# A change to a kernel

A Trainium2 kernel in raw Bass. Each change is traced through the code before it is run; then its result is given, and at the end why.

## The inputs

From the reference program:

~~~python
kernel_name = 'mk_xattn_ffn_d1_seqx_r8_d2ed59'
~~~

The reference program's inputs, by name, type and shape:

~~~text
x: float32 [8, 128, 256]
ctx_2048: float32 [8, 128, 256]
L0_xattn_Wq: float32 [256, 256]
L0_xattn_Wk: float32 [64, 256]
L0_xattn_Wv: float32 [64, 256]
L0_xattn_Wfc: float32 [256, 256]
L0_xattn_bfc: float32 [256]
L0_ffn_Wr: float32 [64, 256]
L0_ffn_router_bias: float32 [64]
L0_ffn_affinity: float32 [64, 4]
L0_ffn_te_W1: float32 [128, 256]
L0_ffn_te_b1: float32 [128]
L0_ffn_te_W2: float32 [4, 128]
L0_ffn_te_b2: float32 [4]
L0_ffn_Wg: float32 [64, 256, 64]
L0_ffn_Wu: float32 [64, 256, 64]
L0_ffn_Wd: float32 [64, 64, 256]
L0_ffn_Sg: float32 [2, 256, 256]
L0_ffn_Su: float32 [2, 256, 256]
L0_ffn_Sd: float32 [2, 256, 256]
~~~

## The kernel

This version passes the check below. Parts that the changes do not touch are left out, as marked.

~~~python
from contextlib import ExitStack
import concourse.bass as bass
# ... lines 3 to 8 stand in the diff
P = 128
B, T, D = 8, 128, 256
NC = D // P
HEADS, GROUPS = 32, 8
J = HEADS // GROUPS
HD = D // HEADS
STRIP = 32
SG = P // STRIP
NG = GROUPS // SG
E, F = 64, 64
TOPK = 4
H_SHARED = 256
N_SHARED = 2
ND = 4
TOK = B * T
HALF = TOK // 2
SHARED_UNITS = N_SHARED * H_SHARED // P
EXPERT_UNITS = E * F // P
UNITS = SHARED_UNITS + EXPERT_UNITS
EPS = 1e-5
# ... lines 29 to 34 stand in the diff
    with ExitStack() as stack:
        def sb(name, shape, dt=F32):
            return stack.enter_context(nc.sbuf_tensor(name, shape, dt))
        def sem(name):
            return stack.enter_context(nc.semaphore(name))
        bank = [stack.enter_context(nc.psum_tensor(f"bank{i}", [P, 512], F32)) for i in range(8)]
        S_ps, ST_ps, O_ps, MA, MB = bank[0:2], bank[2:4], bank[4:6], bank[6], bank[7]
        G_ps, U_ps = bank[0], bank[1]
        ACC = [bank[2:4], bank[4:6]]
        ident = sb("ident", [P, P])
        onesel_raw = sb("onesel_raw", [2 * HEADS, GROUPS * P])
        onesel = sb("onesel", [2 * HEADS, GROUPS * P], F32R)
        jmask = sb("jmask", [2 * HEADS, J])
        inv_t = sb("inv_t", [P, 2])
# ... lines 49 to 51 left out
        wr_n = sb("wr_n", [E, D])
        w1_n = sb("w1_n", [P, D])
        w2_n = sb("w2_n", [ND, P])
        aff_n = sb("aff_n", [E, ND])
        wqT = sb("wqT", [P, NC * D])
# ... lines 57 to 64 stand in the diff
        bfc_b = sb("bfc_b", [P, D])
        b1_c = sb("b1_c", [P, 1])
        b2_b = sb("b2_b", [B, ND])
        rbias_b = sb("rbias_b", [P, E])
# ... lines 69 to 80 stand in the diff
        krep = sb("krep", [P, GROUPS * STRIP], F32R)
        qT = [sb(f"qT{i}", [P, NG * J * T], F32R) for i in range(2)]
        kT = [sb(f"kT{i}", [P, NG * SG * T], F32R) for i in range(2)]
# ... lines 84 to 86 left out
        ml = sb("ml", [P, 2, HEADS, 2], F32R)
        Dm = sb("Dm", [2 * HEADS, J * T], F32R)
        Pr = [sb(f"Pr{g}", [P, J * T]) for g in range(GROUPS)]
        O_sb = [sb(f"O_sb{i}", [P, J * T]) for i in range(NG)]
# ... lines 91 to 97 stand in the diff
        h1T = sb("h1T", [P, B])
        td = sb("td", [B, ND])
        tdm = sb("tdm", [B, 1])
        tds = sb("tds", [B, 1])
        tdr = sb("tdr", [B, 1])
# ... lines 103 to 108 stand in the diff
        rep = sb("rep", [P, B, E + 8])
        sel = sb("sel", [P, B, E])
        lmax = sb("lmax", [P, B])
        ex = sb("ex", [P, B, E])
        z_all = sb("z_all", [P, B])
        z_top = sb("z_top", [P, B])
        cw = sb("cw", [P, B, E])
        cT = sb("cT", [E, TOK])
        raw = [sb(f"raw{i}", [P, 3 * D]) for i in range(2)]
        whi = [sb(f"whi{i}", [P, 3 * D], F32R) for i in range(2)]
        wlo = [sb(f"wlo{i}", [P, 3 * D], F32R) for i in range(2)]
        cb = [sb(f"cb{i}", [P, TOK]) for i in range(2)]
        sil = [sb(f"sil{i}", [P, HALF]) for i in range(2)]
        su = [sb(f"su{i}", [P, HALF]) for i in range(2)]
        hh = [sb(f"hh{i}", [P, HALF]) for i in range(2)]
        hhi = [sb(f"hhi{i}", [P, HALF], F32R) for i in range(2)]
        hlo = [sb(f"hlo{i}", [P, HALF], F32R) for i in range(2)]
        yT = sb("yT", [P, NC, TOK])
        y = sb("y", [P, B * D])
        NW = ["ident", "wq", "wkv", "onesel", "jmask", "wfc", "wr", "w1", "w2", "aff", "bfc", "b1", "b2", "rbias"]
        arrived = {n: sem(f"arrived_{n}") for n in NW}
        x_first, x_rest = sem("x_first"), sem("x_rest")
        ctx_arrived = [sem(f"ctx_arrived{i}") for i in range(2)]
        raw_in = [sem(f"raw_in{i}") for i in range(2)]
        cb_in = [sem(f"cb_in{i}") for i in range(2)]
        c_out = sem("c_out")
        y_out = sem("y_out")
# ... lines 136 to 153 stand in the diff
                return 0 <= k < B
            for n in range(FIRST_N, LOOP[0]):
                body(n, n % 2, has)
# ... lines 157 to 163 left out
        def wait(eng, s, value):
            if isinstance(value, int) and value <= 0:
                return
            eng.wait_ge(s, value)
        block = stack.enter_context(nc.Block())
        @block.sync
        def _(sp):
# ... lines 171 to 215 left out
            with sp.Fori(1, B // 2) as t:
                for i in range(2):
                    sp.wait_ge(pe_T1, 2 * t + i - 1)
                    sp.dma_start(ctx_in[i][:], ctx.rearrange("b p d -> (b p) d")[bass.ds((2 * t + i) * P, P), :])\
                      .then_inc(ctx_arrived[i], 16)
            for u in range(2, SHARED_UNITS):
                sp.wait_ge(g_wlo, u - 1)
                load_unit(u % 2, *shared(u))
# ... lines 224 to 230 stand in the diff
                load_combine(u % 2, u)
            with sp.Fori((SHARED_UNITS + 2) // 2, (UNITS) // 2) as t:
                u = 2 * t
                for i in range(2):
                    sp.wait_ge(g_wlo, u + i - 1)
# ... lines 236 to 290 left out
                u = 2 * t
                for i in range(2):
                    split(i, u + i, 24 * u + 48, True)
# ... lines 294 to 301 stand in the diff
                if has(n + 1):
                    k = n + 1
                    act.wait_ge(pe_QKT, 3 * k + 1)
                    wait(act, pe_ST, 8 * k - 8)
                    if isinstance(k, int) and k < 2:
                        act.wait_ge(g_zero, k + 1)
                    for s in range(SG):
                        last = nc.scalar.activation(
# ... lines 310 to 314 left out
                for g in range(GROUPS):
                    if has(n):
                        act.wait_ge(pe_ST, 8 * n + g + 1)
                        wait(act, pe_PV, 2 * n - 1 + g // SG)
                        nc.scalar.activation(Pr[g][:], ST_ps[g % 2][:], exp, scale=SCALE).then_inc(a_exp, 1)
                    if g == 0 and has(n - 1):
                        evac_O(n - 1, 1)
                    if g == 3 and has(n + 2):
                        k = n + 2
# ... lines 324 to 329 stand in the diff
                        nc.scalar.activation(attnT[:], MB[:, 0:D], copy).then_inc(a_attnT, 1)
                    if g == 5 and has(n + 2):
                        k = n + 2
                        act.wait_ge(pe_PJ, k + 1)
                        wait(act, pe_QKT, 3 * k)
# ... lines 335 to 341 left out
                        nc.scalar.activation(qv[:, :, 0:4:2, :],
                                             MA[:, 0:D].rearrange("p (h a d) -> p h a d", h=HEADS, a=1)
                                             .broadcast_to([P, HEADS, 2, HD]), copy).then_inc(a_qkv, 1)
                    if g == 6 and has(n):
                        evac_O(n, 0)
            def evac_O(k, G):
                act.wait_ge(pe_PV, 2 * k + G + 1)
# ... lines 349 to 362 stand in the diff
                for m in range(2):
                    s = slice(m * D, (m + 1) * D)
                    if pairs:
                        ins = nc.scalar.activation(whi[i][:, s].rearrange("p (c e f) -> p c e f", c=NC, e=2),
                                                   raw[i][:, s].rearrange("p (e c f) -> p c e f", c=NC, e=2), copy)
                    else:
                        ins = nc.scalar.activation(whi[i][:, s], raw[i][:, s], copy)
                ins.then_inc(a_whi, 1)
                wait(act, pe_D, 2 * u - 2)
                nc.scalar.activation(whi[i][:, 2 * D:], raw[i][:, 2 * D:], copy).then_inc(a_whi, 1)
            def silu(v, half):
                act.wait_ge(pe_G, v + 1)
                wait(act, v_su, v - 1)
                nc.scalar.activation(sil[half][:], G_ps[:], ACT.Silu).then_inc(a_sil, 1)
            def hidden_hi(v, half):
# ... lines 378 to 387 stand in the diff
                    silu(v, half)
                    if half == 0:
                        if u + 1 < SHARED_UNITS:
                            weights_hi(1 - u % 2, u + 1, 48 * ((u + 1) // 2 + 1), False)
# ... lines 392 to 401 stand in the diff
                u = 2 * t
                for i in range(2):
# ... lines 404 to 409 left out
            for u in range(UNITS - 2, UNITS):
                for half in range(2):
                    silu(2 * u + half, half)
                    if half == 0 and u + 1 < UNITS:
                        weights_hi(1, u + 1, 24 * (UNITS - 2) + 48, True)
                    hidden_hi(2 * u + half, half)
            act.wait_ge(pe_D, 2 * UNITS)
            for half in range(2):
# ... lines 418 to 461 stand in the diff
                                        AX_X, ALU.max).then_inc(v_max, 1)
            def normalise(k, G):
                src = (MA, MB)[G][:].rearrange("p (j s r) -> p j s r", j=J, s=SG)
                dve.wait_ge(pe_OT, 2 * k + G + 1)
                r = rec[:, G, :].rearrange("p (j s a) -> p j s a", j=J, a=1)
                nc.vector.reciprocal(r, src[:, :, :, HD:HD + 1]).then_inc(v_rec, 1)
                dve.wait_ge(v_rec, 2 * k + G + 1)
                wait(dve, pe_AT, k)
                nc.vector.tensor_tensor(attn[:, G * P:(G + 1) * P].rearrange("p (s j d) -> p j s d", s=SG, j=J),
# ... lines 471 to 476 stand in the diff
                    nc.vector.tensor_copy(qT[1 - odd][:, J * T:], MB[:]).then_inc(v_qT, 1)
# ... lines 478 to 490 stand in the diff
                        kv = krep[:].rearrange("p (g r d) -> p g r d", g=GROUPS, r=4)
                        nc.vector.tensor_tensor(kv[:, :, 2:4, :],
                                                MA[:, D:D + 64].rearrange("p (g a d) -> p g a d", g=GROUPS, a=1)
                                                .broadcast_to([P, GROUPS, 2, HD]), kv[:, :, 0:2, :].bitcast(F32), ALU.subtract)
# ... lines 495 to 507 left out
                if has(n - 1):
# ... lines 509 to 512 left out
                    row = xb_all[:, bass.ds(k * D, D)]
                    nc.vector.tensor_tensor(row, MB[:, 0:D], row, ALU.add).then_inc(v_x2, 1)
                if has(k1):
                    dve.wait_ge(pe_MT, k1 + 1)
                    wait(dve, pe_ST, 8 * k1)
                    if isinstance(k1, int) and k1 == 0:
                        dve.wait_ge(arrived["jmask"], 16)
                    nc.vector.tensor_tensor(Dm[:].rearrange("p (j t) -> p j t", j=J),
# ... lines 521 to 608 stand in the diff
                if n_cb is None:
                    wait(dve, v_hlo, v - 1)
                    nc.vector.tensor_tensor(hh[half][:], U_ps[:], sil[half][:], ALU.mult).then_inc(v_su, 1)
                    dve.wait_ge(v_su, v + 1)
                    nc.vector.engine_nop().then_inc(v_h, 1)
                else:
# ... lines 615 to 617 left out
                    nc.vector.tensor_tensor(hh[half][:], su[half][:], cb[i][:, half * HALF:(half + 1) * HALF],
                                            ALU.mult).then_inc(v_h, 1)
                dve.wait_ge(a_hhi, v + 1)
                nc.vector.tensor_tensor(hlo[half][:], hh[half][:], hhi[half][:].bitcast(F32), ALU.subtract).then_inc(v_hlo, 1)
            for v in range(2 * SHARED_UNITS):
# ... lines 623 to 629 stand in the diff
                    for half in range(2):
                        hidden(2 * (u + i) + half, half, i, 16 * (u - SHARED_UNITS) + 32)
            dve.wait_ge(pe_D, 2 * UNITS)
            for half in range(2):
                nc.vector.tensor_copy(yT[:, 1, half * HALF:(half + 1) * HALF], ACC[half][1][:]).then_inc(v_yT, 1)
# ... lines 635 to 639 left out
        def _(pe):
            mm = nc.tensor.matmul
            def turn(out_, in_):
                k = in_.shape[0]
                return nc.tensor.transpose(out_, in_, ident[0:k, 0:k])
# ... lines 645 to 659 left out
            for c in range(NC):
                last = turn(bank[2][:, NC * P + c * E:NC * P + (c + 1) * E], wr_n[:, c:D:NC])
            last.then_inc(pe_w, 1)
            for n_ in ("w1", "w2", "aff"):
                pe.wait_ge(arrived[n_], 16)
            for c in range(NC):
                turn(bank[3][:, c * P:(c + 1) * P], w1_n[:, c:D:NC])
            turn(bank[3][:, NC * P:NC * P + ND], w2_n[:])
# ... lines 668 to 674 stand in the diff
                def scores_by_query(i):
                    k, G, o = n + 1, i // J, 1 - odd
                    if i == 0:
                        pe.wait_ge(a_kT, k + 1)
                        pe.wait_ge(a_qT, k + 1)
# ... lines 680 to 683 left out
                    if i > 1:
                        pe.wait_ge(v_max, 8 * k + i - 1)
                    mm(S_ps[i % 2][:], qT[o][:, i * T:(i + 1) * T], kT[o][:, G * SG * T:(G + 1) * SG * T],
                       start=True, stop=True).then_inc(pe_S, 1)
                def scores_by_key(g):
# ... lines 689 to 694 stand in the diff
                    mm(ST_ps[g % 2][:], onesel[:, g * P:(g + 1) * P], Dm[:], start=False, stop=True).then_inc(pe_ST, 1)
                def values(k, par, G):
                    pe.wait_ge(g_V, k + 1)
                    pe.wait_ge(a_exp, 8 * k + SG * G + SG)
                    wait(pe, a_O, 2 * k - 1 + G)
                    for s in range(SG):
                        g = SG * G + s
                        last = mm(O_ps[G][rows(s), :], Vw[par][:, g * STRIP:(g + 1) * STRIP], Pr[g][:], start=True, stop=True)
# ... lines 703 to 713 left out
                if has(n + 1):
# ... lines 715 to 717 left out
                    for G in range(NG):
                        last = turn(S_ps[0][:, G * T:(G + 1) * T], krep[:, G * P:(G + 1) * P].bitcast(F32))
# ... lines 720 to 723 left out
                for g in range(GROUPS):
                    if has(n):
                        scores_by_key(g)
                    if g == 0 and has(n + 1):
                        wait(pe, v_x2, n - 1)
                        query_operand(n + 1, 1)
# ... lines 730 to 735 stand in the diff
                            pe.wait_ge(v_qT, n + 2)
                        else:
                            pe.wait_ge(v_x2, n - 1)
                        heads_by_query(n - 1, 1)
                    if g == 3 and has(n + 2):
# ... lines 741 to 744 left out
                        elif has(n + 1):
                            pe.wait_ge(v_qT, n + 2)
                        pe.wait_ge(v_xn, k + 1)
                        for c in range(NC):
                            turn(MB[:, c * T:(c + 1) * T], xn[:, c * P:(c + 1) * P])
# ... lines 750 to 755 stand in the diff
                            pe.wait_ge(a_xcT, n + 3)
                        for c in range(NC):
                            last = turn(MB[:, c * T:(c + 1) * T], attn[:, c * P:(c + 1) * P])
                        last.then_inc(pe_AT, 1)
# ... lines 760 to 766 stand in the diff
                        for c in range(NC):
                            mm(MA[:, 0:D], xcT[:, c * T:(c + 1) * T], wqT[:, c * D:(c + 1) * D], start=(c == 0), stop=(c == NC - 1))
                        for c in range(NC):
                            last = mm(MA[:, D:D + P], xcT[:, D + c * T:D + (c + 1) * T], wkvT[:, c * P:(c + 1) * P],
# ... lines 771 to 774 left out
                    if g == 7 and has(n - 1):
                        pe.wait_ge(a_attnT, n)
                        for c in range(NC):
                            last = mm(MB[:, 0:D], attnT[:, c * T:(c + 1) * T], wfcT[:, c * D:(c + 1) * D],
# ... lines 779 to 783 left out
                if has(n + 1):
                    k = n + 1
                    pe.wait_ge(v_ml, k + 1)
                    if isinstance(k, int) and k == 0:
# ... lines 788 to 806 stand in the diff
            def domains_logits():
# ... lines 808 to 827 stand in the diff
                    if b % (B // 2) == B // 2 - 1:
                        last.then_inc(pe_cT, 1)
            def product(out_, w_hi, w_lo, r_hi, r_lo, chunks, first, last_):
                n_ = 3 * len(chunks)
                i = 0
                for c in chunks:
                    for w, r in ((w_hi, r_hi), (w_hi, r_lo), (w_lo, r_hi)):
                        ins = mm(out_, w(c), r(c), start=(first and i == 0), stop=(last_ and i == n_ - 1))
                        i += 1
                return ins
            def gate_up(v, half, i):
                t = slice(half * HALF, (half + 1) * HALF)
                for m, (bank_, free, done) in enumerate(((G_ps, a_sil, pe_G), (U_ps, v_su, pe_U))):
                    wait(pe, free, v)
                    product(bank_[:], lambda c: whi[i][:, m * D + c * P:m * D + (c + 1) * P],
                            lambda c: wlo[i][:, m * D + c * P:m * D + (c + 1) * P],
                            lambda c: x2hi[:, c, t], lambda c: x2lo[:, c, t], range(NC), True, True).then_inc(done, 1)
            def down(v, half, i, first=False, last_=False):
                pe.wait_ge(v_hlo, v + 1)
                for dh in range(NC):
                    ins = product(ACC[half][dh][:], lambda c: whi[i][:, 2 * D + dh * P:2 * D + (dh + 1) * P],
# ... lines 849 to 862 stand in the diff
            def two_units(u, final=False):
                for i in range(2):
# ... lines 865 to 875 left out
            for q in range(4):
                if q >= 2:
                    pe.wait_ge(v_y, q - 1)
                for b in (2 * q, 2 * q + 1):
                    for dh in range(NC):
# ... lines 881 to 889 stand in the diff
def kernel(**inputs):
    import numpy as _np
# ... lines 892 to 896 left out
    rows = _np.arange(2 * HEADS)
# ... lines 898 to 906 left out
~~~

## The check

Each version is built for the chip and then run in the instruction-level simulator with its race detector on. The run must end, and the outputs must be finite and agree with the reference within bounds. A version can fail by a data race, a semaphore race, a deadlock, NaN or inf, wrong values, a read of memory that it has not written, or a refusal by the build. The simulator fills memory that was never written with NaN and refuses most reads of bytes that still belong to an earlier tile. The race detector takes semaphore waits and drains, with what follows from them, as order. Queue order serves between TensorE's matmuls and transposes, except in the row-tile case below; on another engine it does not order a compute instruction's write after an earlier compute instruction's read, whatever the distance. It also counts as data races, when nothing orders them, two engines on one PSUM bank and 32-partition quadrant, reads included; two matmuls from different row tiles of one tiling mode into one bank and quadrant; and two Pool instructions in which different Q7 cores both read or both write the same 16 partitions, the cores being counted from each operand's start partition. A wait on an engine's compute instruction covers its earlier compute instructions. Most reads of SBUF or PSUM bytes last written under another tensor's name are refused, padding included.

## Change 1, to the kernel above

~~~diff
--- before.py
+++ after.py
@@ -3,6 +3,7 @@
 from concourse import mybir
 F32 = mybir.dt.float32
 F32R = mybir.dt.float32r
+I32 = mybir.dt.int32
 ACT = mybir.ActivationFunctionType
 ALU = mybir.AluOpType
 AX_X = mybir.AxisListType.X
@@ -29,6 +30,15 @@
 SCALE = float(HD) ** -0.5
 GUARD = 1e-8
 FAR = 3.0e38
+GATE = ("logits without the domains' share", "domain logits", "their maximum", "domain logits less their maximum",
+        "one over the domains' sum", "half the domain shares", "shares by domain", "shares for every token",
+        "logits", "largest logit", "logits less their maximum", "logits with bias", "eight largest",
+        "four largest and fillers", "four largest struck out", "chosen", "sum of exp", "exp of the chosen",
+        "their sum", "guarded sum", "one over it", "combine weights", "combine weights by expert")
+LN_STEPS = 14
+ROOT_GUESS = float(0x5F375A86)
+def gate_step(name):
+    return GATE.index(name) + 1
 def build(nc, x, ctx, Wq, Wk, Wv, Wfc, bfc, Wr, rbias, aff, W1, b1, W2, b2, Wg, Wu, Wd, Sg, Su, Sd,
           ident_d, onesel_d, jmask_d, out):
     c_dram = nc.dram_tensor("combine_scratch", (E, TOK), F32, kind="Internal").ap()
@@ -57,8 +67,7 @@
         wfcT = sb("wfcT", [P, NC * D])
         wkvT = sb("wkvT", [P, NC * P])
         wrT = sb("wrT", [P, NC * E])
-        wrT_hi = sb("wrT_hi", [P, NC * E], F32R)
-        wrT_lo = sb("wrT_lo", [P, NC * E], F32R)
+        wrT_hl = sb("wrT_hl", [P, NC, 2, E], F32R)
         w1T = sb("w1T", [P, NC * P])
         w2T = sb("w2T", [P, ND])
         affT = sb("affT", [ND, E])
@@ -69,12 +78,13 @@
         x_all = sb("x_all", [P, B * D])
         ctx_in = [sb(f"ctx_in{i}", [P, D]) for i in range(2)]
         xb_all = sb("xb_all", [P, B * D])
-        stats = [sb(f"stats{i}", [P, B * 6]) for i in range(2)]
-        mv = [sb(f"mv{i}", [P, B * 2]) for i in range(2)]
-        var = [sb(f"var{i}", [P, B]) for i in range(2)]
-        std = [sb(f"std{i}", [P, B]) for i in range(2)]
-        rstd = [sb(f"rstd{i}", [P, B]) for i in range(2)]
-        newton = sb("newton", [P, B])
+        stats = sb("stats", [P, 2, 2, 3])
+        both = sb("both", [P, 2, 2])
+        apart = sb("apart", [P, 2])
+        mean = sb("mean", [P, 2])
+        var = sb("var", [P, 2])
+        rstd = sb("rstd", [P, 2])
+        newton = sb("newton", [P, 2])
         xn = sb("xn", [P, D])
         xcT = sb("xcT", [P, 2 * D])
         qrep = sb("qrep", [P, HEADS * STRIP], F32R)
@@ -91,7 +101,7 @@
         rec = sb("rec", [P, NG, J * SG])
         attn = sb("attn", [P, D])
         attnT = sb("attnT", [P, D])
-        x2n = [sb(f"x2n{i}", [P, D]) for i in range(2)]
+        x2n = sb("x2n", [P, D])
         x2hi = sb("x2hi", [P, NC, TOK], F32R)
         x2lo = sb("x2lo", [P, NC, TOK], F32R)
         xmT = sb("xmT", [P, NC, B])
@@ -103,6 +113,7 @@
         tdn = sb("tdn", [B, ND])
         tdT = sb("tdT", [ND, B])
         tdb = sb("tdb", [ND, B * T])
+        lg_hi = sb("lg_hi", [P, B, E])
         lg = sb("lg", [P, B, E])
         lb = sb("lb", [P, B, E + 8])
         top = sb("top", [P, B, 8])
@@ -136,18 +147,17 @@
         pe_w = sem("pe_w")
         pe_T1, pe_PJ, pe_QKT, pe_S, pe_MT, pe_ST, pe_PV, pe_OT, pe_AT, pe_FC, pe_XT = (
             sem(f"pe_{n}") for n in ("T1", "PJ", "QKT", "S", "MT", "ST", "PV", "OT", "AT", "FC", "XT"))
-        pe_h1, pe_td, pe_tdT, pe_logits, pe_cT = (sem(f"pe_{n}") for n in ("h1", "td", "tdT", "logits", "cT"))
+        pe_lg, pe_h1, pe_td, pe_tdT, pe_dom, pe_cT = (sem(f"pe_{n}") for n in ("lg", "h1", "td", "tdT", "dom", "cT"))
         pe_G, pe_U, pe_D, pe_Y = (sem(f"pe_{n}") for n in ("G", "U", "D", "Y"))
-        a_w, a_std, a_xcT, a_qkv, a_kT, a_qT, a_exp, a_O, a_attnT, a_x2hi = (
-            sem(f"a_{n}") for n in ("w", "std", "xcT", "qkv", "kT", "qT", "exp", "O", "attnT", "x2hi"))
-        a_h1, a_td, a_ex, a_sil, a_hhi, a_whi, a_yT = (sem(f"a_{n}") for n in ("h1", "td", "ex", "sil", "hhi", "whi", "yT"))
-        (v_w, v_const, v_stat, v_ln, v_ln2, v_xn, v_lo, v_qT, v_max, v_mhi, v_ml, v_D, v_rec, v_norm, v_x2,
-         v_stat2, v_x2n, v_x2lo) = (
-            sem(f"v_{n}") for n in ("w", "const", "stat", "ln", "ln2", "xn", "lo", "qT", "max", "mhi", "ml",
-                                    "D", "rec", "norm", "x2", "stat2", "x2n", "x2lo"))
+        a_w, a_xcT, a_qkv, a_kT, a_qT, a_exp, a_O, a_attnT, a_x2hi = (
+            sem(f"a_{n}") for n in ("w", "xcT", "qkv", "kT", "qT", "exp", "O", "attnT", "x2hi"))
+        a_lg, a_h1, a_td, a_ex, a_sil, a_hhi, a_whi, a_yT = (sem(f"a_{n}") for n in ("lg", "h1", "td", "ex", "sil", "hhi", "whi", "yT"))
+        (v_w, v_const, v_ln, v_xn, v_lo, v_qT, v_max, v_mhi, v_ml, v_D, v_rec, v_norm, v_x2, v_x2n, v_x2lo) = (
+            sem(f"v_{n}") for n in ("w", "const", "ln", "xn", "lo", "qT", "max", "mhi", "ml", "D", "rec", "norm",
+                                    "x2", "x2n", "x2lo"))
         v_gate, v_su, v_h, v_hlo, v_yT, v_y = (sem(f"v_{n}") for n in ("gate", "su", "h", "hlo", "yT", "y"))
         g_const, g_zero, g_xb, g_V, g_wlo = (sem(f"g_{n}") for n in ("const", "zero", "xb", "V", "wlo"))
-        FIRST_N, LAST_N = -2, B
+        FIRST_N, LAST_N = -2, B + 1
         LOOP = (2, 6)
         def iterations(eng, body):
             def has(k):
@@ -224,7 +234,7 @@
             for u in range(SHARED_UNITS, SHARED_UNITS + 2):
                 wait(sp, g_wlo, u - 1)
                 load_unit(u % 2, *experts(u))
-            sp.wait_ge(v_gate, GATE_STEPS)
+            sp.wait_ge(v_gate, gate_step("combine weights by expert"))
             sp.dma_start(c_dram, cT[:]).then_inc(c_out, 16)
             sp.wait_ge(c_out, 16)
             for u in range(SHARED_UNITS, SHARED_UNITS + 2):
@@ -294,8 +304,6 @@
         @block.scalar
         def _(act):
             copy, exp = ACT.Copy, ACT.Exp
-            act.wait_ge(v_ln, 1)
-            nc.scalar.activation(std[0][:], var[0][:], ACT.Sqrt).then_inc(a_std, 1)
             act.wait_ge(pe_w, 2)
             nc.scalar.activation(wfcT[:], bank[1][:], copy).then_inc(a_w, 1)
             def body(n, odd, has):
@@ -324,6 +332,12 @@
                         act.wait_ge(pe_T1, k + 1)
                         wait(act, pe_PJ, k)
                         nc.scalar.activation(xcT[:], MB[:], copy).then_inc(a_xcT, 1)
+                    if g == 4 and has(n - 2):
+                        k = n - 2
+                        act.wait_ge(pe_XT, k + 1)
+                        nc.scalar.activation(xmT[:, :, bass.ds(k, 1)], MA[:, D:D + NC].rearrange("p (c a) -> p c a", a=1), copy)
+                        nc.scalar.activation(x2hi[:, :, bass.ds(k * T, T)], MA[:, 0:D].rearrange("p (c t) -> p c t", c=NC),
+                                             copy).then_inc(a_x2hi, 1)
                     if g == 4 and has(n - 1):
                         act.wait_ge(pe_AT, n)
                         wait(act, pe_FC, n - 1)
@@ -349,14 +363,6 @@
                 wait(act, pe_OT, 2 * k - 1 + G)
                 nc.scalar.activation(O_sb[G][:], O_ps[G][:], copy).then_inc(a_O, 1)
             iterations(act, body)
-            act.wait_ge(v_ln2, 1)
-            nc.scalar.activation(std[1][:], var[1][:], ACT.Sqrt).then_inc(a_std, 1)
-            for k in range(B):
-                m = bank[k % 4]
-                act.wait_ge(pe_XT, k + 1)
-                nc.scalar.activation(xmT[:, :, k:k + 1], m[:, D:D + NC].rearrange("p (c a) -> p c a", a=1), copy)
-                nc.scalar.activation(x2hi[:, :, k * T:(k + 1) * T], m[:, 0:D].rearrange("p (c t) -> p c t", c=NC),
-                                     copy).then_inc(a_x2hi, 1)
             def weights_hi(i, u, n_raw, pairs):
                 act.wait_ge(raw_in[i], n_raw)
                 wait(act, pe_U, 2 * u - 2)
@@ -378,10 +384,14 @@
                 act.wait_ge(v_h, v + 1)
                 wait(act, pe_D, v - 1)
                 nc.scalar.activation(hhi[half][:], hh[half][:], copy).then_inc(a_hhi, 1)
-            weights_hi(0, 0, 48, False)
+            for i in range(2):
+                act.wait_ge(pe_lg, i + 1)
+                nc.scalar.activation(lg_hi[:, i * B // 2:(i + 1) * B // 2, :],
+                                     ACC[1][i][:].rearrange("p (b m e) -> p b m e", b=B // 2, m=2)[:, :, 0, :], copy).then_inc(a_lg, 1)
             act.wait_ge(pe_h1, 1)
             act.wait_ge(arrived["b1"], 16)
             nc.scalar.activation(h1T[:], MA[:, 0:B], ACT.Gelu, bias=b1_c[:, 0:1]).then_inc(a_h1, 1)
+            weights_hi(0, 0, 48, False)
             for u in range(SHARED_UNITS):
                 for half in range(2):
                     v = 2 * u + half
@@ -392,10 +402,10 @@
                         else:
                             weights_hi(0, u + 1, 24 * (u + 1) + 48, True)
                     if v == 1:
-                        act.wait_ge(v_gate, 3)
+                        act.wait_ge(v_gate, gate_step("domain logits less their maximum"))
                         nc.scalar.activation(td[:], td[:], exp, accum_out=tds[:, 0:1]).then_inc(a_td, 1)
-                    if v == 4:
-                        act.wait_ge(v_gate, GATE_EX)
+                    if v == 3:
+                        act.wait_ge(v_gate, gate_step("logits less their maximum"))
                         nc.scalar.activation(ex[:], ex[:], exp).then_inc(a_ex, 1)
                     hidden_hi(v, half)
             with act.Fori((SHARED_UNITS) // 2, (UNITS - 2) // 2) as t:
@@ -418,44 +428,43 @@
                 nc.scalar.activation(yT[:, 0, half * HALF:(half + 1) * HALF], ACC[half][0][:], copy).then_inc(a_yT, 1)
         @block.vector
         def _(dve):
-            nc.vector.memset(td[:], 0.0)
+            nc.vector.memset(stats[:], 1.0).then_inc(v_const, 1)
             dve.wait_ge(pe_w, 1)
             for cG in range(NC * NG):
                 nc.vector.tensor_copy(wqT[:, cG * P:(cG + 1) * P].rearrange("p (j s d) -> p j s d", j=J, s=SG),
                                       bank[0][:, cG * P:(cG + 1) * P].rearrange("p (s j d) -> p j s d", j=J, s=SG))
             dve.wait_ge(pe_w, 3)
             nc.vector.tensor_copy(wkvT[:], bank[2][:, 0:NC * P]).then_inc(v_w, 1)
-            dve.wait_ge(arrived["onesel"], 16)
-            nc.vector.tensor_copy(onesel[:], onesel_raw[:]).then_inc(v_const, 1)
-            def aggregate(i, done):
-                for b in range(B):
-                    last = nc.vector.bn_aggr(mv[i][:, 2 * b:2 * b + 2], stats[i][:, 6 * b:6 * b + 6])
-                last.then_inc(done, 1)
-                dve.wait_ge(done, B + 1)
-            def inverse_deviation(i, done):
-                v = mv[i][:].rearrange("p (b m) -> p b m", m=2)[:, :, 1]
-                nc.vector.tensor_scalar(var[i][:], v, EPS, None, ALU.add).then_inc(done, 1)
-                dve.wait_ge(a_std, i + 1)
-                nc.vector.reciprocal(rstd[i][:], std[i][:]).then_inc(done, 1)
-                dve.wait_ge(done, 2)
-                nc.vector.tensor_tensor(newton[:], rstd[i][:], rstd[i][:], ALU.mult).then_inc(done, 1)
-                dve.wait_ge(done, 3)
-                nc.vector.tensor_tensor(newton[:], newton[:], var[i][:], ALU.mult).then_inc(done, 1)
-                dve.wait_ge(done, 4)
-                nc.vector.tensor_scalar(newton[:], newton[:], -0.5, 1.5, ALU.mult, ALU.add).then_inc(done, 1)
-                dve.wait_ge(done, 5)
-                nc.vector.tensor_tensor(rstd[i][:], rstd[i][:], newton[:], ALU.mult).then_inc(done, 1)
-                dve.wait_ge(done, 6)
-            def layernorm(i, src, k, dst, done):
-                nc.vector.tensor_scalar(dst, src, mv[i][:, bass.ds(2 * k, 1)], rstd[i][:, bass.ds(k, 1)],
-                                        ALU.subtract, ALU.mult).then_inc(done, 1)
-            dve.wait_ge(x_first, 16)
-            dve.wait_ge(x_rest, 16)
-            for b in range(B):
-                nc.vector.bn_stats(stats[0][:, 6 * b:6 * b + 6], x_all[:, b * D:(b + 1) * D]).then_inc(v_stat, 1)
-            dve.wait_ge(v_stat, B)
-            aggregate(0, v_stat)
-            inverse_deviation(0, v_ln)
+            dve.wait_ge(v_const, 1)
+            def deviations(n, has):
+                done = [LN_STEPS * (n - FIRST_N)]
+                def step(ins):
+                    done[0] = done[0] + 1
+                    ins.then_inc(v_ln, 1)
+                    dve.wait_ge(v_ln, done[0])
+                for i, k, rows in ((0, n + 2, x_all), (1, n - 2, xb_all)):
+                    if has(k):
+                        dve.wait_ge(x_first if isinstance(k, int) and k == 0 else x_rest, 16)
+                        if i == 1:
+                            dve.wait_ge(v_x2, k + 1)
+                        last = nc.vector.bn_stats(stats[:, i].rearrange("p a s -> p (a s)"), rows[:, bass.ds(k * D, D)])
+                step(last)
+                nc.vector.tensor_tensor(both[:], stats[:, :, 0, 1:3], stats[:, :, 1, 1:3], ALU.add)
+                step(nc.vector.tensor_tensor(apart[:], stats[:, :, 0, 1], stats[:, :, 1, 1], ALU.subtract))
+                nc.vector.tensor_scalar(mean[:], both[:, :, 0], 0.5, None, ALU.mult)
+                nc.vector.tensor_scalar(both[:, :, 1], both[:, :, 1], 1.0 / D, EPS, ALU.mult, ALU.add)
+                step(nc.vector.scalar_tensor_tensor(out=var[:], in0=apart[:], scalar=0.25, in1=apart[:],
+                                                    op0=ALU.mult, op1=ALU.mult))
+                step(nc.vector.tensor_tensor(var[:], var[:], both[:, :, 1], ALU.add))
+                step(nc.vector.tensor_scalar(rstd[:].bitcast(I32), var[:].bitcast(I32), -0.5, ROOT_GUESS, ALU.mult, ALU.add))
+                for _ in range(3):
+                    step(nc.vector.scalar_tensor_tensor(out=newton[:], in0=rstd[:], scalar=-0.5, in1=rstd[:],
+                                                        op0=ALU.mult, op1=ALU.mult))
+                    step(nc.vector.tensor_tensor(newton[:], newton[:], var[:], ALU.mult))
+                    step(nc.vector.scalar_tensor_tensor(out=rstd[:], in0=newton[:], scalar=1.5, in1=rstd[:],
+                                                        op0=ALU.add, op1=ALU.mult))
+            def layernorm(i, src, dst, done):
+                nc.vector.tensor_scalar(dst, src, mean[:, i:i + 1], rstd[:, i:i + 1], ALU.subtract, ALU.mult).then_inc(done, 1)
             def maximum(k, par, g):
                 dve.wait_ge(pe_S, 8 * k + g + 1)
                 nc.vector.tensor_reduce(mx[par][:, J * g:J * g + J], S_ps[g % 2][:].rearrange("p (j t) -> p j t", j=J),
@@ -471,6 +480,7 @@
                                         src[:, :, :, 0:HD], r.broadcast_to([P, J, SG, HD]), ALU.mult).then_inc(v_norm, 1)
             def body(n, odd, has):
                 k1 = n + 1
+                deviations(n, has)
                 if has(k1):
                     dve.wait_ge(pe_QKT, 3 * k1 + 3)
                     wait(dve, pe_ST, 8 * k1 - 8)
@@ -478,13 +488,22 @@
                 if has(n + 2):
                     k = n + 2
                     wait(dve, pe_T1, k)
-                    layernorm(0, x_all[:, bass.ds(k * D, D)], k, xn[:], v_xn)
+                    layernorm(0, x_all[:, bass.ds(k * D, D)], xn[:], v_xn)
+                if has(n - 2):
+                    k = n - 2
+                    wait(dve, pe_XT, k)
+                    layernorm(1, xb_all[:, bass.ds(k * D, D)], x2n[:], v_x2n)
                 for g in range(GROUPS):
                     if has(k1):
                         for i in SCORES_AT[g]:
                             maximum(k1, 1 - odd, i)
                     if g in (1, 2) and has(n - 1):
                         normalise(n - 1, g - 1)
+                    if g == 4 and has(n - 2):
+                        k = n - 2
+                        dve.wait_ge(a_x2hi, k + 1)
+                        nc.vector.tensor_tensor(x2lo[:, :, bass.ds(k * T, T)], MA[:, 0:D].rearrange("p (c t) -> p c t", c=NC),
+                                                x2hi[:, :, bass.ds(k * T, T)].bitcast(F32), ALU.subtract).then_inc(v_x2lo, 1)
                     if g == 5 and has(n + 2):
                         k = n + 2
                         dve.wait_ge(a_qkv, k + 1)
@@ -521,88 +540,84 @@
                                             S_ps[1][0:2 * HEADS, 0:T].rearrange("p (a t) -> p a t", a=1).broadcast_to([2 * HEADS, J, T]),
                                             jmask[:].rearrange("p (j a) -> p j a", a=1).broadcast_to([2 * HEADS, J, T]),
                                             ALU.mult).then_inc(v_D, 1)
-                if has(n - 1):
-                    dve.wait_ge(v_x2, n)
-                    nc.vector.bn_stats(stats[1][:, bass.ds(6 * (n - 1), 6)], row).then_inc(v_stat2, 1)
                 if isinstance(n, int) and n == -2:
+                    dve.wait_ge(arrived["onesel"], 16)
+                    nc.vector.tensor_copy(onesel[:], onesel_raw[:]).then_inc(v_const, 1)
                     nc.vector.tensor_copy(wrT[:], bank[2][:, NC * P:NC * P + NC * E]).then_inc(v_w, 1)
                     dve.wait_ge(v_w, 2)
-                    nc.vector.tensor_copy(wrT_hi[:], wrT[:]).then_inc(v_w, 1)
+                    w = wrT[:].rearrange("p (c e) -> p c e", c=NC)
+                    nc.vector.tensor_copy(wrT_hl[:, :, 0, :], w).then_inc(v_w, 1)
                     dve.wait_ge(v_w, 3)
-                    nc.vector.tensor_tensor(wrT_lo[:], wrT[:], wrT_hi[:].bitcast(F32), ALU.subtract).then_inc(v_w, 1)
+                    nc.vector.tensor_tensor(wrT_hl[:, :, 1, :], w, wrT_hl[:, :, 0, :].bitcast(F32), ALU.subtract).then_inc(v_w, 1)
                     dve.wait_ge(pe_w, 4)
                     nc.vector.tensor_copy(w1T[:], bank[3][:, 0:NC * P])
                     nc.vector.tensor_copy(w2T[:], bank[3][:, NC * P:NC * P + ND])
                     nc.vector.tensor_copy(affT[:], bank[3][0:ND, NC * P + 64:NC * P + 64 + E]).then_inc(v_w, 1)
             iterations(dve, body)
-            dve.wait_ge(v_stat2, B)
-            aggregate(1, v_stat2)
-            inverse_deviation(1, v_ln2)
-            def x2_low(k):
-                dve.wait_ge(a_x2hi, k + 1)
-                t = slice(k * T, (k + 1) * T)
-                nc.vector.tensor_tensor(x2lo[:, :, t], bank[k % 4][:, 0:D].rearrange("p (c t) -> p c t", c=NC),
-                                        x2hi[:, :, t].bitcast(F32), ALU.subtract).then_inc(v_x2lo, 1)
-            for k in range(B):
-                wait(dve, pe_XT, k - 1)
-                layernorm(1, xb_all[:, k * D:(k + 1) * D], k, x2n[k % 2][:], v_x2n)
-                if k >= 1:
-                    x2_low(k - 1)
-            x2_low(B - 1)
-            steps = [0]
-            def step(ins):
-                steps[0] += 1
+            steps = []
+            def step(name, ins):
+                steps.append(name)
                 ins.then_inc(v_gate, 1)
-                dve.wait_ge(v_gate, steps[0])
+                dve.wait_ge(v_gate, gate_step(name))
+            def logits_sum():
+                for i in range(2):
+                    b = slice(i * B // 2, (i + 1) * B // 2)
+                    dve.wait_ge(a_lg, i + 1)
+                    last = nc.vector.tensor_tensor(lg[:, b, :], ACC[1][i][:].rearrange("p (b m e) -> p b m e", b=B // 2, m=2)[:, :, 1, :],
+                                                   lg_hi[:, b, :], ALU.add)
+                step("logits without the domains' share", last)
             def domains_in():
                 dve.wait_ge(pe_td, 1)
                 dve.wait_ge(arrived["b2"], 16)
-                step(nc.vector.tensor_tensor(td[:], MB[0:B, 0:ND], b2_b[:], ALU.add))
-                step(nc.vector.tensor_reduce(tdm[:], td[:], AX_X, ALU.max))
-                step(nc.vector.tensor_scalar(td[:], td[:], tdm[:, 0:1], None, ALU.subtract))
+                step("domain logits", nc.vector.tensor_tensor(td[:], MB[0:B, 0:ND], b2_b[:], ALU.add))
+                step("their maximum", nc.vector.tensor_reduce(tdm[:], td[:], AX_X, ALU.max))
+                step("domain logits less their maximum", nc.vector.tensor_scalar(td[:], td[:], tdm[:, 0:1], None, ALU.subtract))
             def domains_out():
                 dve.wait_ge(a_td, 1)
-                step(nc.vector.reciprocal(tdr[:], tds[:]))
-                step(nc.vector.tensor_scalar(tdn[:], td[:], tdr[:, 0:1], 0.5, ALU.mult, ALU.mult))
+                step("one over the domains' sum", nc.vector.reciprocal(tdr[:], tds[:]))
+                step("half the domain shares", nc.vector.tensor_scalar(tdn[:], td[:], tdr[:, 0:1], 0.5, ALU.mult, ALU.mult))
             def domains_spread():
                 dve.wait_ge(pe_tdT, 1)
-                step(nc.vector.tensor_copy(tdT[:], MA[0:ND, 0:B]))
-                step(nc.vector.tensor_copy(tdb[:].rearrange("p (b t) -> p b t", b=B),
-                                           tdT[:].rearrange("p (b a) -> p b a", a=1).broadcast_to([ND, B, T])))
+                step("shares by domain", nc.vector.tensor_copy(tdT[:], MA[0:ND, 0:B]))
+                step("shares for every token", nc.vector.tensor_copy(
+                    tdb[:].rearrange("p (b t) -> p b t", b=B), tdT[:].rearrange("p (b a) -> p b a", a=1).broadcast_to([ND, B, T])))
+            def logits_whole():
+                dve.wait_ge(pe_dom, 1)
+                dve.wait_ge(arrived["rbias"], 16)
+                step("logits", nc.vector.tensor_tensor(lg[:], MB[:].rearrange("p (b e) -> p b e", b=B), lg[:], ALU.add))
+                step("largest logit", nc.vector.tensor_reduce(lmax[:], lg[:], AX_X, ALU.max))
+                step("logits less their maximum", nc.vector.tensor_tensor(
+                    ex[:], lg[:], lmax[:].rearrange("p (b a) -> p b a", a=1).broadcast_to([P, B, E]), ALU.subtract))
             def top_experts():
-                dve.wait_ge(pe_logits, 1)
-                dve.wait_ge(arrived["rbias"], 16)
-                src = MB[:].rearrange("p (b e) -> p b e", b=B)
                 dve.wait_ge(g_const, 5)
-                nc.vector.tensor_copy(lg[:], src)
-                step(nc.vector.tensor_tensor(lb[:, :, 0:E], src,
-                                             rbias_b[:].rearrange("p (a e) -> p a e", a=1).broadcast_to([P, B, E]), ALU.add))
-                step(nc.vector.tensor_reduce(lmax[:], lg[:], AX_X, ALU.max))
-                step(nc.vector.tensor_tensor(ex[:], lg[:], lmax[:].rearrange("p (b a) -> p b a", a=1).broadcast_to([P, B, E]),
-                                             ALU.subtract))
+                step("logits with bias", nc.vector.tensor_tensor(
+                    lb[:, :, 0:E], lg[:], rbias_b[:].rearrange("p (a e) -> p a e", a=1).broadcast_to([P, B, E]), ALU.add))
                 for b in range(B):
                     ins = nc.vector.max(top[:, b, :], lb[:, b, 0:E])
-                step(ins)
-                step(nc.vector.memset(top[:, :, TOPK:8], FAR))
+                step("eight largest", ins)
+                step("four largest and fillers", nc.vector.memset(top[:, :, TOPK:8], FAR))
                 for b in range(B):
                     ins = nc.vector.match_replace(rep[:, b, :], top[:, b, :], lb[:, b, :], -FAR)
-                step(ins)
-                step(nc.vector.tensor_tensor(sel[:], rep[:, :, 0:E], lb[:, :, 0:E], ALU.not_equal))
+                step("four largest struck out", ins)
+                step("chosen", nc.vector.tensor_tensor(sel[:], rep[:, :, 0:E], lb[:, :, 0:E], ALU.not_equal))
             def combine():
                 dve.wait_ge(a_ex, 1)
-                step(nc.vector.tensor_reduce(z_all[:], ex[:], AX_X, ALU.add))
-                step(nc.vector.tensor_tensor(ex[:], ex[:], sel[:], ALU.mult))
-                step(nc.vector.tensor_reduce(z_top[:], ex[:], AX_X, ALU.add))
-                step(nc.vector.scalar_tensor_tensor(out=z_all[:], in0=z_all[:], scalar=GUARD, in1=z_top[:],
-                                                    op0=ALU.mult, op1=ALU.add))
-                step(nc.vector.reciprocal(z_top[:], z_all[:]))
-                step(nc.vector.tensor_tensor(cw[:], ex[:], z_top[:].rearrange("p (b a) -> p b a", a=1).broadcast_to([P, B, E]),
-                                             ALU.mult))
+                step("sum of exp", nc.vector.tensor_reduce(z_all[:], ex[:], AX_X, ALU.add))
+                step("exp of the chosen", nc.vector.tensor_tensor(ex[:], ex[:], sel[:], ALU.mult))
+                step("their sum", nc.vector.tensor_reduce(z_top[:], ex[:], AX_X, ALU.add))
+                step("guarded sum", nc.vector.scalar_tensor_tensor(out=z_all[:], in0=z_all[:], scalar=GUARD, in1=z_top[:],
+                                                                   op0=ALU.mult, op1=ALU.add))
+                step("one over it", nc.vector.reciprocal(z_top[:], z_all[:]))
+                step("combine weights", nc.vector.tensor_tensor(
+                    cw[:], ex[:], z_top[:].rearrange("p (b a) -> p b a", a=1).broadcast_to([P, B, E]), ALU.mult))
             def combine_by_expert():
                 for i, m in enumerate((MA, MB)):
                     dve.wait_ge(pe_cT, i + 1)
-                    step(nc.vector.tensor_copy(cT[:, i * HALF:(i + 1) * HALF], m[0:E, :]))
-            gate = {0: domains_in, 1: domains_out, 2: domains_spread, 3: top_experts, 4: combine, 6: combine_by_expert}
+                    last = nc.vector.tensor_copy(cT[:, i * HALF:(i + 1) * HALF], m[0:E, :])
+                step("combine weights by expert", last)
+            logits_sum()
+            gate = {0: domains_in, 1: domains_out, 2: domains_spread, 3: logits_whole, 4: top_experts, 5: combine,
+                    6: combine_by_expert}
             def hidden(v, half, i, n_cb):
                 dve.wait_ge(pe_U, v + 1)
                 dve.wait_ge(a_sil, v + 1)
@@ -623,7 +638,7 @@
                 if v in gate:
                     gate[v]()
                 hidden(v, v % 2, 0, None)
-            assert steps[0] == GATE_STEPS, steps
+            assert tuple(steps) == GATE, steps
             with dve.Fori((SHARED_UNITS) // 2, (UNITS) // 2) as t:
                 u = 2 * t
                 for i in range(2):
@@ -668,7 +683,6 @@
             turn(bank[3][0:ND, NC * P + 64:NC * P + 64 + E], aff_n[:]).then_inc(pe_w, 1)
             pe.wait_ge(v_w, 1)
             pe.wait_ge(a_w, 1)
-            pe.wait_ge(v_const, 1)
             def rows(s):
                 return slice(s * STRIP, (s + 1) * STRIP)
             def body(n, odd, has):
@@ -689,6 +703,8 @@
                     G = g // SG
                     if g == 0:
                         pe.wait_ge(v_D, n + 1)
+                        if isinstance(n, int) and n == 0:
+                            pe.wait_ge(v_const, 2)
                     wait(pe, a_exp, 8 * n + g - 1)
                     mm(ST_ps[g % 2][:], kT[odd][:, g * T:(g + 1) * T], qT[odd][:, G * J * T:(G + 1) * J * T],
                        start=True, stop=False)
@@ -730,6 +746,8 @@
                     if g == 1 and has(n - 1):
                         if has(n + 1):
                             pe.wait_ge(a_qT, n + 2)
+                        else:
+                            pe.wait_ge(v_x2lo, n - 2)
                         heads_by_query(n - 1, 0)
                     if g == 2 and has(n - 1):
                         if has(n + 1):
@@ -750,6 +768,20 @@
                         for c in range(NC):
                             last = turn(MB[:, D + c * T:D + (c + 1) * T], ctx_in[odd][:, c * P:(c + 1) * P])
                         last.then_inc(pe_T1, 1)
+                    if g == 4 and has(n - 2):
+                        k = n - 2
+                        pe.wait_ge(v_x2n, k + 1)
+                        if isinstance(k, int) and k == 0:
+                            pe.wait_ge(g_const, 4)
+                        if has(n - 1):
+                            pe.wait_ge(v_norm, 2 * (n - 1) + 1)
+                        else:
+                            pe.wait_ge(v_x2lo, n - 2)
+                        for c in range(NC):
+                            turn(MA[:, c * T:(c + 1) * T], x2n[:, c:D:NC])
+                        for c in range(NC):
+                            last = mm(MA[:, D + c:D + c + 1], x2n[:, c:D:NC], inv_t[:, 0:1], start=True, stop=True)
+                        last.then_inc(pe_XT, 1)
                     if g == 4 and has(n - 1):
                         pe.wait_ge(v_norm, 2 * n)
                         if has(n + 2):
@@ -760,7 +792,9 @@
                     if g == 5 and has(n + 2):
                         k = n + 2
                         pe.wait_ge(a_xcT, k + 1)
-                        if has(n - 1):
+                        if has(n - 2):
+                            pe.wait_ge(v_x2lo, n - 1)
+                        elif has(n - 1):
                             pe.wait_ge(v_norm, 2 * (n - 1) + 1)
                         elif has(n + 1):
                             pe.wait_ge(a_qT, n + 2)
@@ -788,19 +822,18 @@
                         pe.wait_ge(g_const, 3)
                     turn(S_ps[1][:, 0:T], ml[:].rearrange("p z h a -> p (z h a)").bitcast(F32)).then_inc(pe_MT, 1)
             iterations(pe, body)
-            for k in range(B):
-                m = bank[k % 4]
-                pe.wait_ge(v_x2n, k + 1)
-                pe.wait_ge(g_const, 4)
-                wait(pe, v_x2lo, k - 3)
-                for c in range(NC):
-                    turn(m[:, c * T:(c + 1) * T], x2n[k % 2][:, c:D:NC])
-                for c in range(NC):
-                    last = mm(m[:, D + c:D + c + 1], x2n[k % 2][:, c:D:NC], inv_t[:, 0:1], start=True, stop=True)
-                last.then_inc(pe_XT, 1)
-            def domains_hidden():
+            def logits():
                 pe.wait_ge(v_x2lo, B)
                 pe.wait_ge(v_w, 5)
+                for b in range(B):
+                    o = ACC[1][b // (B // 2)][:, (b % (B // 2)) * 2 * E:(b % (B // 2) + 1) * 2 * E]
+                    parts = [(c, xs) for c in range(NC) for xs in (x2hi, x2lo)]
+                    for i, (c, xs) in enumerate(parts):
+                        last = mm(o, xs[:, c, b * T:(b + 1) * T], wrT_hl[:, c].rearrange("p m e -> p (m e)"),
+                                  start=(i == 0), stop=(i == len(parts) - 1))
+                    if b % (B // 2) == B // 2 - 1:
+                        last.then_inc(pe_lg, 1)
+            def domains_hidden():
                 for c in range(NC):
                     last = mm(MA[:, 0:B], w1T[:, c * P:(c + 1) * P], xmT[:, c, :], start=(c == 0), stop=(c == NC - 1))
                 last.then_inc(pe_h1, 1)
@@ -808,20 +841,15 @@
                 pe.wait_ge(a_h1, 1)
                 mm(MB[0:B, 0:ND], h1T[:], w2T[:], start=True, stop=True).then_inc(pe_td, 1)
             def domains_turn():
-                pe.wait_ge(v_gate, 5)
+                pe.wait_ge(v_gate, gate_step("half the domain shares"))
                 turn(MA[0:ND, 0:B], tdn[:]).then_inc(pe_tdT, 1)
-            def logits():
-                pe.wait_ge(v_gate, 7)
+            def domains_share():
+                pe.wait_ge(v_gate, gate_step("shares for every token"))
                 for b in range(B):
-                    o = MB[:, b * E:(b + 1) * E]
-                    t = slice(b * T, (b + 1) * T)
-                    parts = [(c, xs, ws) for c in range(NC) for xs in (x2hi, x2lo) for ws in (wrT_hi, wrT_lo)]
-                    for i, (c, xs, ws) in enumerate(parts):
-                        mm(o, xs[:, c, t], ws[:, c * E:(c + 1) * E], start=(i == 0), stop=False)
-                    last = mm(o, tdb[:, t], affT[:], start=False, stop=True)
-                last.then_inc(pe_logits, 1)
+                    last = mm(MB[:, b * E:(b + 1) * E], tdb[:, b * T:(b + 1) * T], affT[:], start=True, stop=True)
+                last.then_inc(pe_dom, 1)
             def combine_turn():
-                pe.wait_ge(v_gate, GATE_CW)
+                pe.wait_ge(v_gate, gate_step("combine weights"))
                 for b in range(B):
                     m = (MA, MB)[b // (B // 2)]
                     last = turn(m[0:E, (b % (B // 2)) * T:(b % (B // 2) + 1) * T], cw[:, b, :])
@@ -849,14 +877,17 @@
                                   lambda c: wlo[i][:, 2 * D + dh * P:2 * D + (dh + 1) * P],
                                   lambda c: hhi[half][:], lambda c: hlo[half][:], range(1), first, last_)
                 ins.then_inc(pe_D, 1)
+            logits()
             domains_hidden()
-            gate = {0: domains_logits, 1: domains_turn, 2: logits, 5: combine_turn}
+            gate = {0: domains_logits, 1: domains_turn, 2: domains_share, 5: combine_turn}
             for v in range(2 * SHARED_UNITS):
                 u, half = divmod(v, 2)
                 if half == 0:
                     pe.wait_ge(g_wlo, u + 1)
                 gate_up(v, half, u % 2)
                 if v >= 1:
+                    if v == 2:
+                        pe.wait_ge(v_gate, gate_step("logits without the domains' share"))
                     down(v - 1, 1 - half, (v - 1) // 2 % 2, first=(v - 1 < 2))
                 if v in gate:
                     gate[v]()
@@ -881,9 +912,6 @@
                         last = turn(bank[q % 2][:, (b % 2) * D + dh * P:(b % 2) * D + (dh + 1) * P],
                                     yT[:, dh, b * T:(b + 1) * T])
                 last.then_inc(pe_Y, 1)
-GATE_EX = 10
-GATE_CW = 20
-GATE_STEPS = 22
 _INS = ["x", "ctx_2048", "L0_xattn_Wq", "L0_xattn_Wk", "L0_xattn_Wv", "L0_xattn_Wfc", "L0_xattn_bfc", "L0_ffn_Wr",
         "L0_ffn_router_bias", "L0_ffn_affinity", "L0_ffn_te_W1", "L0_ffn_te_b1", "L0_ffn_te_W2", "L0_ffn_te_b2",
         "L0_ffn_Wg", "L0_ffn_Wu", "L0_ffn_Wd", "L0_ffn_Sg", "L0_ffn_Su", "L0_ffn_Sd"]
~~~

### Trace

1. Hunks in order.
- I32, `GATE` (23 names), `LN_STEPS = 14`, `ROOT_GUESS`, `gate_step`.
- `wrT_hi`/`wrT_lo` become `wrT_hl`; `stats`, `mean`, `var`, `rstd` and others become small per-iteration tensors; `x2n` becomes single; `lg_hi` is added.
- Semaphores `pe_lg`, `pe_dom`, `a_lg` are added; several are removed; `LAST_N = B + 1`.
- SP: the combine wait goes by name.
- ACT: Sqrt removed; x2hi/xmT evacuation moves into body at g == 4 from MA; `lg_hi` copies; `weights_hi(0, ...)` moves after the Gelu; exp moves to v == 3.
- DVE: `memset(stats)`, `deviations`, layernorm 1 and x2lo in body, `onesel` moved, gate steps reordered.
- PE: XT moved to g == 4 into MA, `logits` into ACC[1] (banks 4, 5), `domains_share` into MB, new waits.

2. Does `LN_STEPS` match? One step after bn_stats, one for `apart`, two for `var`, one for the guess: 5. Three rounds of three give 9. Total 14. At n = -2 the waits run 1..14; at n = 2, from 57; at n = 9, 155..168. Every n has at least one bn_stats: n = -2..5 has n+2 in 0..7, n = 2..9 has n-2 in 0..7, so `last` is always set.

3. Does the lane without data hold NaN? `memset(stats[:], 1.0).then_inc(v_const, 1)` and `dve.wait_ge(v_const, 1)` precede. Lane 1 at n = -2 then gives apart 0, var 2/256 + EPS: finite. At n = 6..9 lane 0 is stale but finite.

4. DVE hazards in `deviations`. `both` is covered by the wait after `apart`; `mean` and the second in-place `both` by the wait after `var`. `mean` and `rstd` written at n+1 follow layernorm's reads at n: the step wait after bn_stats at n+1 covers earlier DVE instructions. The next bn_stats overwrites `stats` after the waits that closed its reads. No race remains.

5. Are the statistics right? Fields 1:3 are treated as the mean and the sum of squared deviations of each half of 128. Then var = (M2a + M2b)/256 + 0.25·apart², which is exact for equal halves. The Trainium skill does not say the bn_stats layout. The usage fits a record of count, mean and scaled variance.

6. Does the integer guess hold? `tensor_scalar` on int32 views converts to fp32, which the Trainium skill's VectorE page gives as exact only below 2^24. The rounding of about 128 bit units is tiny against the seed's percent-scale error. The value, near 1.6e9 less half the bits, stays in int32. Three Newton rounds, r(1.5 - 0.5·var·r²), bring a few percent to fp32 level.

7. MA during a middle trip, n = 4. PE g == 1 writes heads (3, 0); DVE normalises and reaches `v_norm` 7. XT, k = 2, waits `v_norm >= 2*3+1 = 7`, so DVE has left MA. ACT waits `pe_XT` 3 and reads MA twice; `.then_inc(a_x2hi, 1)` sits on the second. DVE waits `a_x2hi` 3, so the two readers do not meet on the bank. PE g == 5 waits `v_x2lo >= 3` before the projections overwrite MA, which covers ACT through DVE.

8. Ends of the loop. At n = 7, heads wait `v_x2lo >= 5`, XT k = 4 of n = 6. At n = 8, `>= 6`, k = 5. At n = 9, has(8) is false and XT waits `v_x2lo >= 7`, k = 6. At n = 6, heads wait `a_qT` 8, and MA was already taken over at n = 5 behind `v_x2lo`. All hold.

9. Single `x2n`: `wait(dve, pe_XT, k)` precedes layernorm k, so PE has read row k-1. `deviations` waits `v_x2 >= n-1`, produced in the preceding DVE iteration. No cycle there.

10. Cycle through g == 4? DVE's x2lo needs ACT, which needs PE's XT, which needs `v_x2n` (top of the DVE body) and `v_norm` from g == 1. PE's key scores at g = 4 need exp up to g = 2, earlier on ACT. PE next needs `v_x2lo` at g == 5, after DVE's maxima for g <= 4. The placement of `scores_by_query` in the g loop is left out; XT does not depend on later maxima. No cycle appears.

11. `inv_t`: `if isinstance(k, int) and k == 0: pe.wait_ge(g_const, 4)`. With `LOOP = (2, 6)`, k = 0 falls at n = 2, inside the Fori, where n is an expression. So is this wait ever emitted? It is not: the static trips n = -2..1 have no n-2, and the static tail starts at k = 4. What else orders the Pool write of `inv_t`? `values` waits `pe.wait_ge(g_V, k + 1)` for k = 0 well before n = 2, and a wait on a Pool instruction covers its earlier ones. If the constants precede Pool's first V work, this closes the read. The Pool lines are left out, so this is the residual risk.

12. `onesel` is copied at n = -2 with `v_const` reaching 2; PE waits `v_const` 2 at n == 0, an int, before the first read. `wrT_hl` reaches `v_w` 4, `affT` 5; `logits` waits 5.

13. `logits`: banks 4 and 5 were O_ps, last read by ACT at n = 8. `v_x2lo >= 8` follows `a_x2hi` 8 on ACT, later than those evacuations. Each batch writes 128 columns in one finished group of four; four batches fill 512. A later start clears bits only, not data, as the Trainium skill's PSUM page says. ACT copies columns m = 0, DVE adds m = 1 after `a_lg`; each instruction has one PSUM input. Banks 4 and 5 are reused by `down(1)` at v == 2, after `gate_step("logits without the domains' share")` = 1, which comes after both ACT copies and both adds.

14. Gate names by DVE order: 1; v0 2-4; v1 5-6; v2 7-8; v3 9-11; v4 12-16; v5 17-22; v6 23. This equals `GATE` entry by entry, so the assert passes. `logits_sum` and `combine_by_expert` each step once, on the last instruction.

15. Gate cycles: PE v0 td needs `a_h1`, issued before ACT's weights. ACT v1 needs step 4 (DVE v0). PE v1 needs 6 (DVE v1, after `a_td`). PE v2 needs 8 (DVE v2). DVE v3 needs `pe_dom` from PE v2; ACT v3 needs 11, set before DVE's hidden(3). PE v5 needs 22, set at DVE v5 before hidden(5). Each wait is met by earlier work. MB: td is read by step 2 before `domains_share`; its sums are read by step 9 before `combine_turn`. MA: h1 is read before `a_h1`, tdT by step 7.

16. Space: `lg_hi` adds 2048 bytes, `x2n` gives back 1024 and the statistics several hundred, so growth is small. The semaphore count falls.

17. Forecast. No certain fault was found. The riskiest new access is XT into MA between heads and projections, closed by `pe.wait_ge(v_x2lo, n - 1)`. The weak point is the never-emitted `g_const` wait for `inv_t`, which leans on `pe.wait_ge(g_V, k + 1)`; if that failed, the result would be a data race or a read of memory that it has not written. A pass is the likelier result.

Verdict before the run: it passes the check (chance of passing: 77 in 100).

### Result

The version passed the check.

## Why change 1 passed

A near version failed with a data race:

~~~text
PsumBankConflict: PSUM bank conflict (core 0): PE WRITE(bank6) and the earlier DVE READ(bank6) both use PSUM bank 6, partitions 0-31, and nothing orders them: the earlier instruction is DVE instruction #353 and engine PE is only synchronized with DVE instructions through #352.
Prior Instruction I-1684 : DVE TensorTensor wait:S[a_x2hi]>=6 out=[dt.float32r@x2lo_set+640:[[2048, 128], [1024, 2], [1, 128]]] in=[dt.float32@bank6_set:[[512, 128], [1, 256]], dt.float32@x2hi_set+640:[[2048, 128], [1024, 2], [1, 128]]] op=AluOpType.subtract  update:S[v_x2lo]++1
[cut]
~~~

From that version to this one:

~~~diff
--- before.py
+++ after.py
@@ -747,4 +747,6 @@
                         if has(n + 1):
                             pe.wait_ge(a_qT, n + 2)
+                        else:
+                            pe.wait_ge(v_x2lo, n - 2)
                         heads_by_query(n - 1, 0)
                     if g == 2 and has(n - 1):
@@ -774,4 +776,6 @@
                         if has(n - 1):
                             pe.wait_ge(v_norm, 2 * (n - 1) + 1)
+                        else:
+                            pe.wait_ge(v_x2lo, n - 2)
                         for c in range(NC):
                             turn(MA[:, c * T:(c + 1) * T], x2n[:, c:D:NC])
~~~

The weakest place is bank 6 (`MA`) once the projections end. In middle trips `pe.wait_ge(v_x2lo, n - 1)` at g == 5 holds PE until DVE has read `MA`; from n = 6, has(n + 2) is false and that wait is gone.

At n = 7, DVE's x2lo for k = 5 waits `a_x2hi` 6 and reads `MA`. At n = 8, has(9) is false, so `heads_by_query(n - 1, 0)` no longer waits on `a_qT`; the added `else` with `pe.wait_ge(v_x2lo, n - 2)` asks for 6, exactly that read's increment.

The near version lacked this branch. Its message names the DVE subtract with `S[a_x2hi]>=6` and a PE write to bank 6. The PE instruction is not printed; it is likely `heads_by_query(7, 0)`. One trip earlier, at n = 7, `pe.wait_ge(v_D, n + 1)` in `scores_by_key` asks for 8 before the heads; DVE sets it after its g loop of n = 6, so after the x2lo read for k = 4. At n = 8 has(n) is false, so no such wait remains.

The rule comes from the check and the message: two engines on one PSUM bank and quadrant need an order. The Trainium skill's PSUM page makes it a hardware error too. Harm on a chip needs the two accesses to overlap in time, which was not run.

The trace in hindsight. The forecast was right. Step 8 decided it: "At n = 8, `>= 6`, k = 5" is the very wait whose absence failed in the near version. 

Step 17 ranked the g == 5 projection wait as the main closure, while the near run points to the heads at the tail, which step 8 had closed.

The pass settles, for the checker, the doubt over `inv_t` in step 11, which rested on left-out Pool lines and the left-out loop, and the score placement in step 10. It also supports the bn_stats layout guessed in step 5. None of that is settled for the chip.

To carry over. When a per-iteration use of a shared PSUM bank is added to a software pipeline, list every writer of that bank in the draining trips, where guarded waits drop out, and check that each still waits for the last reader.
